# A change to a kernel

A Trainium2 kernel in raw Bass. Each change is traced through the code before it is run; then its result is given, and at the end why.

## The inputs

From the reference program:

~~~python
kernel_name = 'mk_seq_postln_d1_jaxref_r4_63a783'
_drawn_inputs = setup_inputs
def setup_inputs(seed: int=0):
    np.random.seed(seed)
    _w = jnp.asarray
    def _L0_attn_setup():
        import jax, jax.numpy as jnp
        import numpy as np
        import math
        D_MODEL = 256
        NHEAD = 16
        FACTOR = 5
        key = jax.random.key(seed)
        ks = jax.random.split(key, 9)
        d = D_MODEL
        s = 1.0 / math.sqrt(d)
        x = jax.random.normal(ks[0], (2, 512, d), dtype=jnp.float32)
        Wq = jax.random.normal(ks[1], (d, d), dtype=jnp.float32) * s
        bq = jnp.zeros((d,), dtype=jnp.float32)
        Wk = jax.random.normal(ks[2], (d, d), dtype=jnp.float32) * s
        bk = jnp.zeros((d,), dtype=jnp.float32)
        Wv = jax.random.normal(ks[3], (d, d), dtype=jnp.float32) * s
        bv = jnp.zeros((d,), dtype=jnp.float32)
        Wo = jax.random.normal(ks[4], (d, d), dtype=jnp.float32) * s
        bo = jnp.zeros((d,), dtype=jnp.float32)
        return {'x': x, 'Wq': Wq, 'bq': bq, 'Wk': Wk, 'bk': bk, 'Wv': Wv, 'bv': bv, 'Wo': Wo, 'bo': bo}
    _L0_attn_in = _L0_attn_setup()
    def _L0_ffn_setup():
        import jax, jax.numpy as jnp
        import numpy as np
        DIM = 256
        HIDDEN = 768
        SCALE = 1.0 / 127.0
        def _dequant(w_int, dtype):
            return w_int.astype(dtype) * jnp.asarray(SCALE, dtype)
        key = jax.random.key(seed)
        k_x, k_g, k_u, k_d = jax.random.split(key, 4)
        x = jax.random.normal(k_x, (4, 512, DIM), dtype=jnp.float32)
        w_gate = jax.random.randint(k_g, (HIDDEN, DIM), -127, 128, dtype=jnp.int32)
        w_up = jax.random.randint(k_u, (HIDDEN, DIM), -127, 128, dtype=jnp.int32)
        w_down = jax.random.randint(k_d, (DIM, HIDDEN), -127, 128, dtype=jnp.int32)
        return {'x': x, 'w_gate': w_gate, 'w_up': w_up, 'w_down': w_down}
    _L0_ffn_in = _L0_ffn_setup()
    _d = {'L0_attn_x': _L0_attn_in['x'], 'L0_attn_Wq': _L0_attn_in['Wq'], 'L0_attn_bq': _L0_attn_in['bq'], 'L0_attn_Wk': _L0_attn_in['Wk'], 'L0_attn_bk': _L0_attn_in['bk'], 'L0_attn_Wv': _L0_attn_in['Wv'], 'L0_attn_bv': _L0_attn_in['bv'], 'L0_attn_Wo': _L0_attn_in['Wo'], 'L0_attn_bo': _L0_attn_in['bo'], 'L0_ffn_w_gate': _L0_ffn_in['w_gate'], 'L0_ffn_w_up': _L0_ffn_in['w_up'], 'L0_ffn_w_down': _L0_ffn_in['w_down']}
    _x0 = _d['L0_attn_x']
    _d['L0_attn_x'] = jax.random.normal(jax.random.fold_in(jax.random.key(seed), 1), (16, 512, 256), dtype=_x0.dtype)
    del _x0
    return _d
def setup_inputs(seed=0):
    import zlib
    import numpy as np
    out = dict(_drawn_inputs(seed))
    spreads = {'L0_attn_bq': (0.0, 0.1),
     'L0_attn_bk': (0.0, 0.1),
     'L0_attn_bv': (0.0, 0.1),
     'L0_attn_bo': (0.0, 0.1)}
    factors = {}
    for name, (base, spread) in spreads.items():
        noise = np.random.default_rng([zlib.crc32(name.encode()), seed]).standard_normal(out[name].shape)
        drawn = base * np.exp(spread * noise) if base else spread * noise
        out[name] = jnp.asarray(drawn.astype(out[name].dtype))
    for name, factor in factors.items():
        out[name] = (out[name] * factor).astype(out[name].dtype)
    return out
~~~

## The kernel

This version passes the check below. Parts that the changes do not touch are left out, as marked.

~~~python
from contextlib import ExitStack
import numpy as np
import concourse.bass as bass
from concourse import mybir
B, L, DM = 16, 512, 256
H, D = 16, 16
HID = 768
TOP = 31
P = 128
C = DM // P
NT = L // P
HG = P // 32
NG = H // HG
NF = HID // P
VW = 32
PAIRS = H * NT // 2
GP = PAIRS // NG
TILES = 2 * PAIRS
SCALE = float(D) ** -0.5
# ... lines 20 to 37 stand in the diff
        def ps(name, shape):
            return ctx.enter_context(nc.psum_tensor(name, shape, F32))
        def sem(name):
            return ctx.enter_context(nc.semaphore(name))
        ident = sb("ident", [P, P])
        ones = sb("ones", [1, P])
        wqk = [sb(f"w{n}", [P, C, NG, HG, 32]) for n in "qk"]
        bqk = [sb(f"b{n}", [P, NG]) for n in "qk"]
        wv = sb("wv", [P, C, DM])
        wo = sb("wo", [P, C, DM])
        bvr = sb("bvr", [1, DM])
        bor = sb("bor", [1, DM])
        wint = sb("wint", [P, 3, C * HID], I32)
# ... lines 51 to 53 left out
        minus_half = sb("minus_half", [P, NT])
        xTs = sb("xTs", [P, C, L])
        xs = sb("xs", [P, NT, DM])
        QKT = [sb(f"{n}T", [P, NG, L]) for n in "QK"]
        V = sb("V", [P, NT, H, VW])
        ctxs = sb("ctxs", [P, NT, H, D])
        ctxr = sb("ctxr", [P, L])
        rden = sb("rden", [P, NT, HG])
        ctxT = sb("ctxT", [P, C, L])
        res = sb("res", [P, NT, DM])
        stats = sb("stats", [P, NT, 6])
        mv = sb("mv", [P, NT, 2])
        veps = sb("veps", [P, NT])
        rstd = sb("rstd", [P, NT])
        x1 = sb("x1", [P, NT, DM])
        x1T = sb("x1T", [P, C, L])
        th = sb("th", [P, L])
# ... lines 71 to 81 stand in the diff
        S_ps = [ps(f"S_ps{a}", [P, L]) for a in range(2)]
        PT_ps = [ps(f"PT_ps{a}", [P, L]) for a in range(2)]
        ctxT_ps = ps("ctxT_ps", [P, L])
        side_ps = [ps(f"side_ps{a}", [P, L]) for a in range(2)]
        work_ps = ps("work_ps", [P, L])
        w_loaded = sem("w_loaded")
        ffn_loaded = sem("ffn_loaded")
        xT_loaded = sem("xT_loaded")
        x_loaded = sem("x_loaded")
# ... lines 91 to 102 stand in the diff
        keep_done = sem("keep_done")
        p_done = sem("p_done")
        pT_done = sem("pT_done")
        pT_copied = sem("pT_copied")
        pv_done = sem("pv_done")
        raw_copied = sem("raw_copied")
        turned_done = sem("turned_done")
        rden_done = sem("rden_done")
        ctx_taken = sem("ctx_taken")
        ctxT_done = sem("ctxT_done")
# ... lines 113 to 115 left out
        stats_done = sem("stats_done")
        mv_done = sem("mv_done")
        ln_step = sem("ln_step")
        x1_done = sem("x1_done")
        x1T_done = sem("x1T_done")
        x1T_copied = sem("x1T_copied")
        gate_done = sem("gate_done")
        th_done = sem("th_done")
        hg_done = sem("hg_done")
        h_done = sem("h_done")
# ... lines 126 to 132 stand in the diff
            eng.nop(nofuse=True)
        @block.sync
        def _(sp):
            def load_xT(b):
                sp.dma_start(xTs[:, :, :], xT[b].rearrange("(c p) t -> p c t", p=P)).then_inc(xT_loaded, 16)
            def load_x(b):
                sp.dma_start(xs[:, :, :], x[b].rearrange("(n p) d -> p n d", p=P)).then_inc(x_loaded, 16)
# ... lines 140 to 145 stand in the diff
                    sp.dma_start(wqk[w][:, c, :, :, 0:D],
                                 src[c * P:(c + 1) * P, :].rearrange("p (g s d) -> p g s d", g=NG, s=HG)
                                 ).then_inc(w_loaded, 16)
            for w, src in ((0, bq), (1, bk)):
                for i in range(HG):
                    sp.dma_start(bqk[w][32 * i:32 * i + D, :],
                                 src[i]).then_inc(w_loaded, 16)
            sp.dma_start(wv[:, :, :], wvT.rearrange("(c p) n -> p c n", p=P)).then_inc(w_loaded, 16)
            sp.dma_start(bvr[:, :], bv.rearrange("(a n) -> a n", a=1)).then_inc(w_loaded, 16)
            load_x(0)
            def steps(b, last):
                sp.wait_ge(proj_done, b * 12 + 12)
                load_xT(b if last else b + 1)
                sp.wait_ge(res_done, b * 4 - 2)
                load_x(b)
                sp.wait_ge(out_done, b * NT)
                store(b - 1)
            sp.wait_ge(proj_done, 12)
            load_xT(1)
            with sp.Fori(1, B - 1) as b:
                steps(b, False)
            steps(B - 1, True)
            sp.wait_ge(out_done, B * NT)
            store(B - 1)
            sp.wait_ge(stored, 16 * (B + 1))
            sp.wait_ge(xT_loaded, 16 * (B + 1))
        @block.scalar
        def _(act):
            act.dma_start(ident[:, :], ident_in).then_inc(w_loaded, 16)
            act.dma_start(wo[:, :, :], woT.rearrange("(c p) n -> p c n", p=P)).then_inc(ffn_loaded, 16)
            act.dma_start(bor[:, :], bo.rearrange("(a n) -> a n", a=1)).then_inc(ffn_loaded, 16)
            for i, w in enumerate((wgT, wuT, wdT)):
                act.dma_start(wint[:, i, :].rearrange("p (c n) -> p c n", n=w.shape[1]),
                              w.rearrange("(c p) n -> p c n", p=P)).then_inc(ffn_loaded, 16)
            def project_copy(G, grp, what):
                act.wait_ge(proj_done, 3 * G + what + 1)
                if what < 2:
                    nc.scalar.activation(QKT[what][:, grp, :], work_ps[:, :], ACT.Identity,
                                         bias=bqk[what][:, grp:grp + 1]).then_inc(proj_copied, 1)
                else:
# ... lines 186 to 197 stand in the diff
                    if k % GP == CTX_SLOT and not (first and k < GP) and not (rest and k >= GP):
# ... lines 199 to 221 stand in the diff
                        for i in range(2):
                            act.wait_ge(ctxT_done, b * 2 - 1 + i)
                            nc.scalar.activation(ctxT[:, :, i * 2 * P:(i + 1) * 2 * P]
                                                 .rearrange("p c (n t) -> p n c t", n=2),
                                                 side_ps[i][:, :].rearrange("p (n c t) -> p n c t", n=2, c=C),
                                                 ACT.Copy).then_inc(ctxT_copied, 1)
                    if k == X1_T:
                        for i in range(2):
                            act.wait_ge(x1T_done, b * 2 - 1 + i)
                            nc.scalar.activation(x1T[:, :, i * 2 * P:(i + 1) * 2 * P]
                                                 .rearrange("p c (n t) -> p n c t", n=2),
                                                 side_ps[i][:, :].rearrange("p (n c t) -> p n c t", n=2, c=C),
                                                 ACT.Copy).then_inc(x1T_copied, 1)
                    if k in FFN_SLOTS:
                        act.wait_ge(gate_done, (b - 1) * NF + FFN_SLOTS[k] + 1)
                        nc.scalar.activation(th[:, :], side_ps[0][:, :], ACT.Tanh, scale=0.5).then_inc(th_done, 1)
            act.wait_ge(consts_done, 3)
            act.wait_ge(w_loaded, 16 * N_W + 16)
# ... lines 240 to 247 stand in the diff
            slots(B, False, True)
        @block.tensor
        def _(pe):
            def project_products(grp, what):
                if what < 2:
                    for c in range(C):
                        mm = nc.tensor.matmul(work_ps[:, :], wqk[what][:, c, grp, :, :].rearrange("p s d -> p (s d)"),
                                              xTs[:, c, :], start=(c == 0), stop=(c == C - 1))
                else:
                    n = HG * D
                    for t in range(NT):
                        o = work_ps[:, t * n:(t + 1) * n]
                        for c in range(C):
                            nc.tensor.matmul(o, xTs[:, c, t * P:(t + 1) * P], wv[:, c, grp * n:(grp + 1) * n],
# ... lines 262 to 287 stand in the diff
                    pe.wait_ge(proj_copied, 3 * G + 3)
                    if not first_group:
                        pe.wait_ge(raw_copied, G)
                pe.wait_ge(pT_copied, T0 + 2)
                for n in range(NT):
                    mm = nc.tensor.matmul(ctxT_ps[32 * strip:32 * strip + VW, q0 * P:(q0 + 2) * P],
                                          V[:, n, grp * HG + strip, :], PT[:, j % 2, :, n * P:(n + 1) * P],
                                          start=(n == 0), stop=(n == NT - 1), tile_position=(0, 32 * strip))
                mm.then_inc(pv_done, 1)
            def turn_context(G):
                pe.wait_ge(raw_copied, G)
                pe.wait_ge(proj_copied, 3 * (G + 3))
                for n in range(NT):
                    tr = nc.tensor.transpose(work_ps[:, n * P:(n + 1) * P], ctxr[:, n * P:(n + 1) * P], ident[:, :])
                tr.then_inc(turned_done, 1)
# ... lines 303 to 328 stand in the diff
                    for i in range(2):
                        for n in range(2):
                            for c in range(C):
                                tr = nc.tensor.transpose(
                                    side_ps[i][:, (n * C + c) * P:(n * C + c + 1) * P],
                                    ctxs[:, 2 * i + n, c * P // D:(c + 1) * P // D, :].rearrange("p h d -> p (h d)"),
                                    ident[:, :])
                        tr.then_inc(ctxT_done, 1)
                if k == OUT_PROJ:
                    for i in range(2):
                        pe.wait_ge(ctxT_copied, b * 2 - 1 + i)
                        for n in range(2):
# ... lines 341 to 345 left out
                            mm = nc.tensor.matmul(o, ones[:, :], bor[:, :], start=False, stop=True)
                        mm.then_inc(oproj_done, 1)
                if k == X1_T:
                    pe.wait_ge(x1_done, b * NT)
                    for i in range(2):
                        for n in range(2):
                            for c in range(C):
                                tr = nc.tensor.transpose(side_ps[i][:, (n * C + c) * P:(n * C + c + 1) * P],
                                                         x1[:, 2 * i + n, c * P:(c + 1) * P], ident[:, :])
                        tr.then_inc(x1T_done, 1)
                if k in FFN_SLOTS:
# ... lines 357 to 361 left out
                    for i, w in enumerate((wg, wu)):
                        for c in range(C):
                            mm = nc.tensor.matmul(side_ps[i][:, :], w[:, c, f * P:(f + 1) * P], x1T[:, c, :],
                                                  start=(c == 0), stop=(c == C - 1))
                    mm.then_inc(gate_done, 1)
                if k == DOWN:
                    pe.wait_ge(h_done, b * NF)
                    for i in range(2):
                        for n in range(2):
                            t = 2 * i + n
                            for f in range(NF):
                                mm = nc.tensor.matmul(side_ps[i][:, n * DM:(n + 1) * DM],
                                                      hT[:, f, t * P:(t + 1) * P], wd[:, f, :],
                                                      start=(f == 0), stop=(f == NF - 1))
                        mm.then_inc(down_done, 1)
# ... lines 377 to 389 stand in the diff
            with pe.Fori(1, B) as b:
                slots(b, False, False)
# ... lines 392 to 418 stand in the diff
                nc.vector.reciprocal(rden[:, :, :], turned[:, :, :, D]).then_inc(rden_done, 1)
                dve.wait_ge(rden_done, G)
                nc.vector.tensor_tensor(ctxs[:, :, grp * HG:(grp + 1) * HG, :], turned[:, :, :, 0:D],
                                        rden[:, :, :].unsqueeze(3).to_broadcast([P, NT, HG, D]),
                                        ALU.mult).then_inc(ctx_taken, 1)
            def residual(b, i, ready, base):
                src = base[:, :, :]
                for h in range(2):
                    dve.wait_ge(ready, b * 2 - 1 + h)
                    nc.vector.tensor_tensor(res[:, 2 * h:2 * h + 2, :],
                                            side_ps[h][:, :].rearrange("p (n d) -> p n d", n=2),
                                            src[:, 2 * h:2 * h + 2, :], ALU.add).then_inc(res_done, 1)
                n0 = (b - 1) * 4 + 2 * i
                for t in range(NT):
                    dve.wait_ge(res_done, n0 + 1 + t // 2)
                    nc.vector.bn_stats(stats[:, t, :], res[:, t, :]).then_inc(stats_done, 1)
                for t in range(NT):
                    wait_apart(dve, stats_done, (b - 1) * 2 * NT + i * NT + t + 1)
                    nc.vector.bn_aggr(mv[:, t, :], stats[:, t, :]).then_inc(mv_done, 1)
            def slots(b, first, rest):
# ... lines 439 to 449 stand in the diff
                        continue
                    if k == OUT_PROJ:
                        dve.wait_ge(x_loaded, b * 16)
                        residual(b, 0, oproj_done, xs)
                    if k - 1 in FFN_SLOTS:
                        n = (b - 1) * NF + FFN_SLOTS[k - 1] + 1
                        dve.wait_ge(th_done, n)
                        nc.vector.scalar_tensor_tensor(out=hgs[:, :], in0=th[:, :], scalar=1.0, in1=side_ps[0][:, :],
                                                       op0=ALU.add, op1=ALU.mult).then_inc(hg_done, 1)
                        dve.wait_ge(hg_done, n)
                        nc.vector.scalar_tensor_tensor(out=hT[:, FFN_SLOTS[k - 1], :], in0=hgs[:, :], scalar=0.5,
                                                       in1=side_ps[1][:, :], op0=ALU.mult,
                                                       op1=ALU.mult).then_inc(h_done, 1)
                    if k == DOWN:
# ... lines 464 to 469 stand in the diff
            nc.vector.memset(V[:, :, :, D:D + 1], 1.0).then_inc(consts_done, 1)
            slots(0, True, False)
            with dve.Fori(1, B) as b:
                slots(b, False, False)
# ... lines 474 to 492 stand in the diff
                wait_apart(pool, mv_done, (n + 1) * NT)
                nc.gpsimd.tensor_scalar(veps[:, :], mv[:, :, 1], EPS, None, ALU.add).then_inc(ln_step, 1)
                pool.wait_ge(ln_step, 2 * n + 1)
                nc.gpsimd.tensor_tensor(rstd[:, :], veps[:, :], minus_half[:, :], ALU.pow).then_inc(ln_step, 1)
                wait_apart(pool, ln_step, 2 * n + 2)
                for t in range(NT):
                    nc.gpsimd.tensor_scalar(dst[:, t, :], res[:, t, :], mv[:, t, 0:1], rstd[:, t:t + 1],
                                            ALU.subtract, ALU.mult).then_inc(done, 1)
# ... lines 501 to 513 stand in the diff
                        layer_norm(b, 0, x1, x1_done)
                    if k == DOWN + 1:
# ... lines 516 to 521 stand in the diff
                nc.gpsimd.tensor_scalar(w[:, :, :].rearrange("p a n -> p (a n)"), wint[:, i, :], DEQ, None,
                                        ALU.mult).then_inc(deq_done, 1)
            slots(0, True, False)
# ... lines 525 to 531 stand in the diff
    from concourse.bass_utils import run_bass_kernel_spmd as _run
    laid_out = {
        "xT": L0_attn_x.transpose(0, 2, 1), "x": L0_attn_x,
        "wqT": L0_attn_Wq.T, "wkT": L0_attn_Wk.T, "wvT": L0_attn_Wv.T, "woT": L0_attn_Wo.T,
        "bq": L0_attn_bq.reshape(NG, HG, D).transpose(1, 2, 0), "bk": L0_attn_bk.reshape(NG, HG, D).transpose(1, 2, 0),
# ... lines 537 to 542 stand in the diff
    for name in _INS:
        a = np.ascontiguousarray(laid_out[name])
        arrays[f"in_{name}"] = a
        args.append(nc.dram_tensor(f"in_{name}", a.shape, mybir.dt.from_np(a.dtype), kind="ExternalInput").ap())
    out = nc.dram_tensor("out", (B, L, DM), F32, kind="ExternalOutput").ap()
    build(nc, *args, out)
    r = _run(nc, [arrays], core_ids=[0])
    return r.results[0]["out"]
~~~

## The check

Each version is built for the chip and then run in the instruction-level simulator with its race detector on. The run must end, and the outputs must be finite and agree with the reference within bounds. A version can fail by a data race, a semaphore race, a deadlock, NaN or inf, wrong values, a read of memory that it has not written, or a refusal by the build. The simulator fills memory that was never written with NaN and refuses most reads of bytes that still belong to an earlier tile. The race detector takes semaphore waits and drains, with what follows from them, as order. Queue order serves between TensorE's matmuls and transposes, except in the row-tile case below; on another engine it does not order a compute instruction's write after an earlier compute instruction's read, whatever the distance. It also counts as data races, when nothing orders them, two engines on one PSUM bank and 32-partition quadrant, reads included; two matmuls from different row tiles of one tiling mode into one bank and quadrant; and two Pool instructions in which different Q7 cores both read or both write the same 16 partitions, the cores being counted from each operand's start partition. A wait on an engine's compute instruction covers its earlier compute instructions. Most reads of SBUF or PSUM bytes last written under another tensor's name are refused, padding included.

## Change 1, to the kernel above

~~~diff
--- before.py
+++ after.py
@@ -20,18 +20,34 @@
 DEQ = float(np.float32(1.0 / 127.0))
 EPS = 1e-5
 GONE = -3.0e38
-CTX_T, OUT_PROJ, X1_T, FFN0, DOWN = 3, 4, 6, 7, 19
+Z = 1.8
+ABS_TO_SD = float(np.sqrt(np.pi / 2))
+NB = 8
+BW = L // NB
+NC = NB * 8
+RANKS = 24
+LEAST = TOP - RANKS
+REMOVE = -1.0e30
+FINISH = 1
+CHECK = 2
+PROB = 3
+TURN = 4
+PV = 5
+CTX_T, OUT_PROJ, X1_T, FFN0, DOWN = 6, 7, 9, 10, 22
 FFN_SLOTS = {FFN0 + 2 * f: f for f in range(NF)}
-PROJ_SLOTS = {3: 0, 4: 1, 5: 2}
-CTX_SLOT = 2
+CTX_SLOT = PV
+PROJ_SLOTS = {6: (0,), 7: (1, 2)}
 F32 = mybir.dt.float32
 I32 = mybir.dt.int32
+BF16 = mybir.dt.bfloat16
 ALU = mybir.AluOpType
 ACT = mybir.ActivationFunctionType
 def pair_place(j):
     grp, r = divmod(j, GP)
     return grp, r // 2, 2 * (r % 2)
-def build(nc, xT, x, wqT, wkT, wvT, woT, bq, bk, bv, bo, wgT, wuT, wdT, ident_in, out):
+def due(lag, k, first, rest):
+    return (k >= lag and not rest) or (k < lag and not first)
+def build(nc, xT, x, wqT, wkT, wvT, woT, bq, bk, bv, bo, wgT, wuT, wdT, ident_in, ranks_in, out):
     with ExitStack() as ctx:
         def sb(name, shape, dt=F32):
             return ctx.enter_context(nc.sbuf_tensor(name, shape, dt))
@@ -71,11 +87,31 @@
         hgs = sb("hgs", [P, L])
         hT = sb("hT", [P, NF, L])
         outs = sb("outs", [P, NT, DM])
-        S = sb("S", [P, 4, 2, L])
-        W = sb("W", [P, 2, L])
-        top = sb("top", [P, 4, 2, 32])
+        S = sb("S", [P, 8, 2, L])
+        W = sb("W", [P, L])
+        above = sb("above", [P, 2, L], BF16)
+        remove = sb("remove", [P, P], BF16)
+        junk = sb("junk", [P, 2, L], BF16)
+        ssum = sb("ssum", [P, 2, 2])
+        sabs = sb("sabs", [P, 2, 2])
+        cnt = sb("cnt", [P, 2, 2])
+        mean = sb("mean", [P, 2])
+        guess = sb("guess", [P, 2])
+        top = sb("top", [P, 4, 2, 8])
+        cand = sb("cand", [P, 2, 2, NB, 8])
+        left = sb("left", [P, 2, NC])
+        best = sb("best", [P, 2, RANKS])
+        hit = sb("hit", [P, 2, RANKS])
+        counts = sb("counts", [P, RANKS])
+        hidden = sb("hidden", [P, 2])
+        flag = sb("flag", [P, 2, 3, 2])
+        flag_i = sb("flag_i", [1, 4], I32)
+        onesc = sb("onesc", [P, 1])
+        thr = sb("thr", [P, 4, 2])
+        gtop = sb("gtop", [P, 32])
+        limit = sb("limit", [P, 8, 2])
         nmax = sb("nmax", [P, 4, 2])
-        E = sb("E", [P, 2, 2, L])
+        E = sb("E", [P, 4, 2, L])
         keep = sb("keep", [P, 2, L])
         Pm = sb("Pm", [P, 2, 2, L])
         PT = sb("PT", [P, 2, 2, L])
@@ -91,12 +127,22 @@
         pads_zero = sem("pads_zero")
         consts_done = sem("consts_done")
         deq_done = sem("deq_done")
+        remove_set = sem("remove_set")
         proj_done = sem("proj_done")
         proj_copied = sem("proj_copied")
         scores_done = sem("scores_done")
         s_copied = sem("s_copied")
         max_done = sem("max_done")
         dve_step = sem("dve_step")
+        general_step = sem("general_step")
+        abs_done = sem("abs_done")
+        mask_done = sem("mask_done")
+        y_done = sem("y_done")
+        cnt_done = sem("cnt_done")
+        y_used = sem("y_used")
+        flag_done = sem("flag_done")
+        flag_summed = sem("flag_summed")
+        flag_copied = sem("flag_copied")
         thr_done = sem("thr_done")
         nmax_done = sem("nmax_done")
         exp_done = sem("exp_done")
@@ -126,7 +172,7 @@
         down_done = sem("down_done")
         out_done = sem("out_done")
         stored = sem("stored")
-        N_W = 14
+        N_W = 15
         block = ctx.enter_context(nc.Block())
         def wait_apart(eng, s, value):
             eng.wait_ge(s, value)
@@ -140,6 +186,7 @@
             def store(b):
                 sp.dma_start(out[b].rearrange("(n p) d -> p n d", p=P), outs[:, :, :]).then_inc(stored, 16)
             load_xT(0)
+            sp.dma_start(counts[:, :], ranks_in).then_inc(w_loaded, 16)
             sp.wait_ge(pads_zero, 4)
             for w, src in ((0, wqT), (1, wkT)):
                 for c in range(C):
@@ -186,12 +233,23 @@
                     nc.scalar.activation(V[:, :, grp * HG:(grp + 1) * HG, 0:D],
                                          work_ps[:, 0:NT * HG * D].rearrange("p (n h d) -> p n h d", n=NT, h=HG),
                                          ACT.Copy).then_inc(proj_copied, 1)
-            def copy_scores(T0, j, buffers_used):
-                for a in range(2):
-                    act.wait_ge(scores_done, T0 + a + 1)
-                    if buffers_used:
-                        act.wait_ge(p_done, T0 + a - 7)
-                    nc.scalar.activation(S[:, j % 4, a, :], S_ps[a][:, :], ACT.Copy).then_inc(s_copied, 1)
+            def scores_and_sums(T, k, first):
+                for a in range(2):
+                    act.wait_ge(scores_done, T + a + 1)
+                    if not (first and k < 8):
+                        act.wait_ge(p_done, T + a - 15)
+                    nc.scalar.activation(S[:, k % 8, a, :], S_ps[a][:, :], ACT.Copy,
+                                         accum_out=ssum[:, k % 2, a:a + 1]).then_inc(s_copied, 1)
+                    if not (first and k < 1):
+                        act.wait_ge(cnt_done, T + a - 1)
+                    nc.scalar.activation(junk[:, a, :], S_ps[a][:, :], ACT.Abs,
+                                         accum_out=sabs[:, k % 2, a:a + 1]).then_inc(abs_done, 1)
+            def count_above(T, k):
+                for a in range(2):
+                    act.wait_ge(mask_done, T + a + 1)
+                    act.wait_ge(abs_done, T + a + 1)
+                    nc.scalar.activation(junk[:, a, :], above[:, a, :], ACT.Copy,
+                                         accum_out=cnt[:, k % 2, a:a + 1]).then_inc(cnt_done, 1)
             def slots(b, first, rest):
                 for k in range(PAIRS):
                     T = b * TILES + 2 * k
@@ -199,23 +257,30 @@
                         act.wait_ge(pv_done, b * PAIRS + k - CTX_SLOT)
                         nc.scalar.activation(ctxr[:, :], ctxT_ps[:, :], ACT.Copy).then_inc(raw_copied, 1)
                     if not rest:
-                        copy_scores(T + 2, k + 1, not (first and k + 1 < 4))
+                        scores_and_sums(T, k, first)
+                    if due(CHECK, k, first, rest):
+                        act.wait_ge(flag_summed, b * PAIRS + k - CHECK + 1)
+                        nc.scalar.activation(flag_i[0:1, 2 * (k % 2):2 * (k % 2) + 2], PT_ps[0][0:1, 0:2],
+                                             ACT.Copy).then_inc(flag_copied, 1)
+                    if not rest:
+                        count_above(T, k)
                         for a in range(2):
-                            act.wait_ge(nmax_done, T + a + 1)
-                            if not (first and k < 2):
-                                act.wait_ge(p_done, T + a - 3)
-                            nc.scalar.activation(E[:, k % 2, a, :], S[:, k % 4, a, :], ACT.Exp,
+                            act.wait_ge(nmax_done, b * PAIRS + k + 1)
+                            if not (first and k < 4):
+                                act.wait_ge(p_done, T + a - 7)
+                            nc.scalar.activation(E[:, k % 4, a, :], S[:, k % 8, a, :], ACT.Exp,
                                                  bias=nmax[:, k % 4, a:a + 1], scale=SCALE).then_inc(exp_done, 1)
-                    if (k == 0 and not first) or (k > 0 and not rest):
+                    if due(TURN, k, first, rest):
                         for a in range(2):
-                            act.wait_ge(pT_done, T - 2 + a + 1)
-                            if not (first and k < 3):
-                                act.wait_ge(pv_done, b * PAIRS + k - 2)
-                            nc.scalar.activation(PT[:, (k - 1) % 2, a, :], PT_ps[a][:, :],
+                            act.wait_ge(pT_done, T - 2 * TURN + a + 1)
+                            if not (first and k < TURN + 2):
+                                act.wait_ge(pv_done, b * PAIRS + k - TURN - 1)
+                            nc.scalar.activation(PT[:, (k - TURN) % 2, a, :], PT_ps[a][:, :],
                                                  ACT.Copy).then_inc(pT_copied, 1)
                     if not rest and k % GP in PROJ_SLOTS:
                         m = k // GP
-                        project_copy(b * NG + m + 3, (m + 3) % NG, PROJ_SLOTS[k % GP])
+                        for what in PROJ_SLOTS[k % GP]:
+                            project_copy(b * NG + m + 3, (m + 3) % NG, what)
                     if first:
                         continue
                     if k == CTX_T:
@@ -240,8 +305,6 @@
             for G in range(3):
                 for what in range(3):
                     project_copy(G, G, what)
-                if G == 0:
-                    copy_scores(0, 0, False)
             slots(0, True, False)
             with act.Fori(1, B) as b:
                 slots(b, False, False)
@@ -262,26 +325,41 @@
                                              start=(c == 0), stop=False)
                         mm = nc.tensor.matmul(o, ones[:, :], bvr[:, grp * n:(grp + 1) * n], start=False, stop=True)
                 mm.then_inc(proj_done, 1)
-            def scores(T0, G, j, used):
-                grp, strip, q0 = pair_place(j)
-                if j % GP == 0:
+            def scores(T, G, k, first):
+                grp, strip, q0 = pair_place(k)
+                if k % GP == 0:
                     pe.wait_ge(proj_copied, 3 * G + 2)
                 for a in range(2):
-                    if used:
-                        pe.wait_ge(s_copied, T0 + a - 1)
+                    if not (first and k == 0):
+                        pe.wait_ge(y_used, T + a - 1)
                     lo = 32 * strip
                     q = (q0 + a) * P
                     nc.tensor.matmul(S_ps[a][:, :], QKT[0][lo:lo + D, grp, q:q + P], QKT[1][lo:lo + D, grp, :],
                                      start=True, stop=True, tile_position=(lo, 0)).then_inc(scores_done, 1)
-            def transposes(T0, j, used):
-                for a in range(2):
-                    pe.wait_ge(p_done, T0 + a + 1)
-                    if used:
-                        pe.wait_ge(pT_copied, T0 + a - 1)
-                    for n in range(NT):
-                        tr = nc.tensor.transpose(PT_ps[a][:, n * P:(n + 1) * P],
-                                                 Pm[:, j % 2, a, n * P:(n + 1) * P], ident[:, :])
-                    tr.then_inc(pT_done, 1)
+            def remove_above(T):
+                for a in range(2):
+                    pe.wait_ge(mask_done, T + a + 1)
+                    pe.wait_ge(abs_done, T + a + 1)
+                    nc.tensor.matmul(S_ps[a][:, :], remove[:, :], above[:, a, :], start=False, stop=True,
+                                     skip_group_check=True).then_inc(y_done, 1)
+            def sum_flags(n, k, first):
+                pe.wait_ge(flag_done, n + 1)
+                if not (first and k < 5):
+                    pe.wait_ge(pT_copied, 2 * n - 4)
+                for i in range(3):
+                    mm = nc.tensor.matmul(PT_ps[0][0:1, 0:2], onesc[:, :], flag[:, k % 2, i, :],
+                                          start=(i == 0), stop=(i == 2))
+                mm.then_inc(flag_summed, 1)
+            def turn(T0, n, j, a, first, k):
+                pe.wait_ge(p_done, T0 + a + 1)
+                if not (first and k == TURN):
+                    pe.wait_ge(pT_copied, T0 + a - 1)
+                if a == 0:
+                    pe.wait_ge(flag_copied, n)
+                for i in range(NT):
+                    tr = nc.tensor.transpose(PT_ps[a][:, i * P:(i + 1) * P],
+                                             Pm[:, j % 2, a, i * P:(i + 1) * P], ident[:, :])
+                tr.then_inc(pT_done, 1)
             def values(T0, G, j, first_group):
                 grp, strip, q0 = pair_place(j)
                 if j % GP == 0:
@@ -303,26 +381,36 @@
             def slots(b, first, rest):
                 for k in range(PAIRS):
                     T = b * TILES + 2 * k
+                    n = b * PAIRS + k
                     if not rest:
-                        nj = (k + 1) % PAIRS
-                        scores(T + 2, b * NG + (k + 1) // GP, nj, True)
-                    if (k < 2 and not first) or (k >= 2 and not rest):
-                        j = (k - 2) % PAIRS
-                        values(T - 4, b * NG + (k - 2) // GP, j, first and k == 2)
+                        scores(T, b * NG + k // GP, k, first)
+                    if due(CHECK, k, first, rest):
+                        sum_flags(n - CHECK, k, first)
+                    if rest:
+                        flags_out = b * PAIRS - 1 + min(k, 1)
+                    else:
+                        flags_out = n - CHECK + 1
+                    if due(TURN, k, first, rest):
+                        turn(T - 2 * TURN, flags_out, (k - TURN) % PAIRS, 0, first, k)
+                    if not rest:
+                        remove_above(T)
+                    if due(TURN, k, first, rest):
+                        turn(T - 2 * TURN, flags_out, (k - TURN) % PAIRS, 1, first, k)
+                    if due(PV, k, first, rest):
+                        values(T - 2 * PV, b * NG + (k - PV) // GP, (k - PV) % PAIRS, first and k == PV)
                     if k % GP == CTX_SLOT and not (first and k < GP) and not (rest and k >= GP):
                         turn_context(b * NG + k // GP)
                     if not rest and k % GP in PROJ_SLOTS:
-                        m, what = k // GP, PROJ_SLOTS[k % GP]
-                        if what == 0 and not (first and m == 0):
-                            pe.wait_ge(ctx_taken, b * NG + m)
-                        if what == 0:
-                            pe.wait_ge(xT_loaded, (b + 1 + (m > 0)) * 16)
-                        pe.wait_ge(proj_copied, (b * NG + m + 3) * 3 + what)
-                        project_products((m + 3) % NG, what)
+                        m = k // GP
+                        for what in PROJ_SLOTS[k % GP]:
+                            if what == 0:
+                                if not (first and m == 0):
+                                    pe.wait_ge(ctx_taken, b * NG + m)
+                                pe.wait_ge(xT_loaded, (b + 1 + (m > 0)) * 16)
+                            pe.wait_ge(proj_copied, (b * NG + m + 3) * 3 + what)
+                            project_products((m + 3) % NG, what)
                     if not first:
                         tail(b, k)
-                    if (k == 0 and not first) or (k > 0 and not rest):
-                        transposes(T - 2, (k - 1) % PAIRS, not (first and k == 1))
             def tail(b, k):
                 if k == CTX_T:
                     pe.wait_ge(ctx_taken, b * NG)
@@ -377,13 +465,12 @@
             pe.wait_ge(consts_done, 3)
             pe.wait_ge(w_loaded, 16 * N_W + 16)
             pe.wait_ge(xT_loaded, 16)
+            pe.wait_ge(remove_set, 2)
             for G in range(3):
                 for what in range(3):
                     if G + what:
                         pe.wait_ge(proj_copied, 3 * G + what)
                     project_products(G, what)
-                if G == 0:
-                    scores(0, 0, 0, False)
             slots(0, True, False)
             pe.wait_ge(ffn_loaded, 16 * 5)
             pe.wait_ge(deq_done, 3)
@@ -392,27 +479,98 @@
             slots(B, False, True)
         @block.vector
         def _(dve):
-            def search(T0, U0, j):
-                buf = top[:, j % 4, :, :]
-                for r in range(4):
+            steps = [0]
+            def mark(ins):
+                ins.then_inc(dve_step, 1)
+                steps[0] += 1
+                return steps[0]
+            def row_max(T, k, a):
+                wait_apart(dve, s_copied, T + a + 1)
+                nc.vector.max(top[:, k % 4, a, :], S[:, k % 8, a, :]).then_inc(max_done, 1)
+            def finish(T, k, between):
+                c, sorted_to = k % 2, [0, 0]
+                for r in range(3):
                     for a in range(2):
+                        src = cand[:, c, a, :, :].rearrange("p g e -> p (g e)") if r == 0 else left[:, a, :]
                         if r == 0:
-                            wait_apart(dve, s_copied, T0 + a + 1)
-                            nc.vector.max(buf[:, a, 0:8], S[:, j % 4, a, :]).then_inc(max_done, 1)
-                            continue
-                        dve.wait_ge(dve_step, U0 + 4 * r - 2 + a - 1)
-                        mx = nc.vector.max(buf[:, a, 8 * r:8 * r + 8], W[:, a, :])
-                        mx.then_inc(dve_step, 1) if r < 3 else mx.then_inc(thr_done, 1)
-                    if r == 3:
+                            wait_apart(dve, y_used, T + a + 1)
+                        else:
+                            dve.wait_ge(dve_step, sorted_to[a])
+                        sorted_to[a] = mark(nc.vector.max(best[:, a, 8 * r:8 * r + 8], src))
+                    if r == 2:
+                        between(2)
                         break
                     for a in range(2):
-                        if r == 0:
-                            wait_apart(dve, max_done, T0 + a + 1)
-                        else:
-                            dve.wait_ge(dve_step, U0 + 4 * r + a - 1)
-                        nc.vector.match_replace(out=W[:, a, :], in_to_replace=buf[:, a, 8 * r:8 * r + 8],
-                                                in_values=(S[:, j % 4, a, :] if r == 0 else W[:, a, :]),
-                                                imm_value=GONE).then_inc(dve_step, 1)
+                        src = cand[:, c, a, :, :].rearrange("p g e -> p (g e)") if r == 0 else left[:, a, :]
+                        dve.wait_ge(dve_step, sorted_to[a])
+                        sorted_to[a] = mark(nc.vector.match_replace(
+                            out=left[:, a, :], in_to_replace=best[:, a, 8 * r:8 * r + 8], in_values=src,
+                            imm_value=GONE))
+                    between(r)
+                h = mark(nc.vector.tensor_reduce(hidden[:, :], cand[:, c, :, :, 7], mybir.AxisListType.X, ALU.max))
+                for a in range(2):
+                    dve.wait_ge(cnt_done, T + a + 1)
+                    dve.wait_ge(dve_step, sorted_to[a])
+                    sorted_to[a] = mark(nc.vector.scalar_tensor_tensor(
+                        out=hit[:, a, :], in0=counts[:, :], scalar=cnt[:, c, a:a + 1], in1=best[:, a, :],
+                        op0=ALU.is_equal, op1=ALU.mult, accum_out=thr[:, k % 4, a:a + 1]))
+                mark(nc.vector.tensor_scalar(flag[:, c, 0, :], cnt[:, c, :], float(LEAST), None, ALU.is_lt))
+                mark(nc.vector.tensor_scalar(flag[:, c, 1, :], cnt[:, c, :], float(TOP), None, ALU.is_ge))
+                between(3)
+                dve.wait_ge(dve_step, max(steps[0], h))
+                nc.vector.tensor_tensor(flag[:, c, 2, :], hidden[:, :], thr[:, k % 4, :],
+                                        ALU.is_gt).then_inc(flag_done, 1)
+            def split(T, k, first, step):
+                if step < 2:
+                    row_max(T, k, step)
+                if step == 2:
+                    dve.wait_ge(abs_done, T + 2)
+                    m = mark(nc.vector.tensor_scalar(mean[:, :], ssum[:, k % 2, :], 1.0 / L, None, ALU.mult))
+                    dve.wait_ge(dve_step, m)
+                    g = mark(nc.vector.scalar_tensor_tensor(out=guess[:, :], in0=sabs[:, k % 2, :],
+                                                            scalar=Z * ABS_TO_SD / L, in1=mean[:, :],
+                                                            op0=ALU.mult, op1=ALU.add))
+                    split.guess = g
+                if step == 3:
+                    for a in range(2):
+                        if not (first and k == 0):
+                            dve.wait_ge(cnt_done, T + a - 1)
+                            dve.wait_ge(y_done, T + a - 1)
+                        dve.wait_ge(dve_step, split.guess)
+                        nc.vector.tensor_scalar(above[:, a, :], S[:, k % 8, a, :], guess[:, a:a + 1], None,
+                                                ALU.is_ge).then_inc(mask_done, 1)
+            def candidates(T, k):
+                for a in range(2):
+                    wait_apart(dve, y_done, T + a + 1)
+                    for g in range(NB):
+                        mx = nc.vector.max(cand[:, k % 2, a, g, :], S_ps[a][:, g * BW:(g + 1) * BW])
+                    mx.then_inc(y_used, 1)
+            def general(j, a):
+                dve.drain()
+                dve.sem_clear(general_step)
+                n = 0
+                for r in range(4):
+                    src = S[:, j % 8, a, :] if r == 0 else W[:, :]
+                    if r:
+                        dve.wait_ge(general_step, n)
+                    nc.vector.max(gtop[:, 8 * r:8 * r + 8], src).then_inc(general_step, 1)
+                    n += 1
+                    dve.wait_ge(general_step, n)
+                    if r < 3:
+                        nc.vector.match_replace(out=W[:, :], in_to_replace=gtop[:, 8 * r:8 * r + 8], in_values=src,
+                                                imm_value=GONE).then_inc(general_step, 1)
+                        n += 1
+                nc.vector.tensor_copy(thr[:, j % 4, a:a + 1], gtop[:, TOP - 1:TOP]).then_inc(general_step, 1)
+                dve.wait_ge(general_step, n + 1)
+                dve.drain()
+            def check(n, k):
+                j = (k - CHECK) % PAIRS
+                wait_apart(dve, flag_copied, n + 1)
+                for a in range(2):
+                    flagged = dve.value_load(flag_i[0:1, 2 * (k % 2) + a:2 * (k % 2) + a + 1], min_val=0, max_val=3 * P)
+                    with dve.If(flagged > 0):
+                        general(j, a)
+                nc.vector.tensor_copy(limit[:, j % 8, :], thr[:, j % 4, :]).then_inc(thr_done, 1)
             def normalise(grp, G):
                 turned = work_ps[:, :].rearrange("p (n h v) -> p n h v", n=NT, h=HG)
                 dve.wait_ge(turned_done, G)
@@ -439,11 +597,22 @@
                 if not first:
                     dve.drain()
                     dve.sem_clear(dve_step)
+                steps[0] = 0
                 for k in range(PAIRS):
                     T = b * TILES + 2 * k
                     m = k // GP
+                    def between(step):
+                        if not rest:
+                            split(T, k, first, step)
+                    if due(FINISH, k, first, rest):
+                        finish(T - 2, (k - FINISH) % PAIRS, between)
+                    else:
+                        for step in range(4):
+                            between(step)
+                    if due(CHECK, k, first, rest):
+                        check(b * PAIRS + k - CHECK, k)
                     if not rest:
-                        search(T, 10 * k, k)
+                        candidates(T, k)
                     if k % GP == CTX_SLOT and not (first and m == 0) and not (rest and m > 0):
                         normalise((m + 3) % NG, b * NG + m)
                     if first:
@@ -464,6 +633,7 @@
                         residual(b, 1, down_done, x1)
             for t in (*wqk, *bqk):
                 nc.vector.memset(t[:], 0.0).then_inc(pads_zero, 1)
+            nc.vector.memset(onesc[:, :], 1.0)
             nc.vector.memset(ones[:, :], 1.0).then_inc(consts_done, 1)
             nc.vector.memset(V[:, :, :, D:VW], 0.0).then_inc(consts_done, 1)
             dve.wait_ge(consts_done, 2)
@@ -474,19 +644,19 @@
             slots(B, False, True)
         @block.gpsimd
         def _(pool):
-            def probabilities(T0, j, first, k):
-                for a in range(2):
-                    wait_apart(pool, thr_done, T0 + a + 1)
-                    if not (first and k < 2):
+            def probabilities(T0, n, j, first, k):
+                for a in range(2):
+                    wait_apart(pool, thr_done, n + 1)
+                    if not (first and k == PROB):
                         wait_apart(pool, p_done, T0 + a - 1)
-                    nc.gpsimd.tensor_scalar(keep[:, a, :], S[:, j % 4, a, :], top[:, j % 4, a, TOP - 1:TOP], None,
+                    nc.gpsimd.tensor_scalar(keep[:, a, :], S[:, j % 8, a, :], limit[:, j % 8, a:a + 1], None,
                                             ALU.is_ge).then_inc(keep_done, 1)
                 for a in range(2):
                     pool.wait_ge(keep_done, T0 + a + 1)
                     pool.wait_ge(exp_done, T0 + a + 1)
-                    if not (first and k < 3):
+                    if not (first and k < PROB + 2):
                         pool.wait_ge(pT_done, T0 + a - 3)
-                    nc.gpsimd.tensor_tensor(Pm[:, j % 2, a, :], E[:, j % 2, a, :], keep[:, a, :],
+                    nc.gpsimd.tensor_tensor(Pm[:, j % 2, a, :], E[:, j % 4, a, :], keep[:, a, :],
                                             ALU.mult).then_inc(p_done, 1)
             def layer_norm(b, i, dst, done):
                 n = (b - 1) * 2 + i
@@ -501,13 +671,12 @@
             def slots(b, first, rest):
                 for k in range(PAIRS):
                     T = b * TILES + 2 * k
-                    if (k == 0 and not first) or (k > 0 and not rest):
-                        probabilities(T - 2, (k - 1) % PAIRS, first, k)
                     if not rest:
-                        for a in range(2):
-                            wait_apart(pool, max_done, T + a + 1)
-                            nc.gpsimd.tensor_scalar(nmax[:, k % 4, a:a + 1], top[:, k % 4, a, 0:1], -SCALE, None,
-                                                    ALU.mult).then_inc(nmax_done, 1)
+                        wait_apart(pool, max_done, T + 2)
+                        nc.gpsimd.tensor_scalar(nmax[:, k % 4, :], top[:, k % 4, :, 0], -SCALE, None,
+                                                ALU.mult).then_inc(nmax_done, 1)
+                    if due(PROB, k, first, rest):
+                        probabilities(T - 2 * PROB, b * PAIRS + k - PROB, (k - PROB) % PAIRS, first, k)
                     if first:
                         continue
                     if k == OUT_PROJ + 1:
@@ -516,6 +685,10 @@
                         pool.wait_ge(stored, 16 * b)
                         layer_norm(b, 1, outs, out_done)
             nc.gpsimd.memset(minus_half[:, :], -0.5)
+            nc.gpsimd.memset(remove[:, :], 0.0).then_inc(remove_set, 1)
+            pool.wait_ge(remove_set, 1)
+            nc.gpsimd.affine_select(out=remove[:, :], in_=remove[:, :], compare_op=ALU.not_equal, fill=REMOVE,
+                                    base=0, pattern=[[-1, P]], channel_multiplier=1).then_inc(remove_set, 1)
             nc.gpsimd.memset(outs[:, :, :], 0.0).then_inc(stored, 16)
             pool.wait_ge(ffn_loaded, 16 * 5)
             for i, w in enumerate((wg, wu, wd)):
@@ -525,7 +698,7 @@
             with pool.Fori(1, B) as b:
                 slots(b, False, False)
             slots(B, False, True)
-_INS = ["xT", "x", "wqT", "wkT", "wvT", "woT", "bq", "bk", "bv", "bo", "wgT", "wuT", "wdT", "ident"]
+_INS = ["xT", "x", "wqT", "wkT", "wvT", "woT", "bq", "bk", "bv", "bo", "wgT", "wuT", "wdT", "ident", "ranks"]
 def kernel(L0_attn_x, L0_attn_Wq, L0_attn_bq, L0_attn_Wk, L0_attn_bk, L0_attn_Wv, L0_attn_bv, L0_attn_Wo,
            L0_attn_bo, L0_ffn_w_gate, L0_ffn_w_up, L0_ffn_w_down):
     import concourse.bacc as _bacc
@@ -537,6 +710,7 @@
         "bv": L0_attn_bv, "bo": L0_attn_bo,
         "wgT": L0_ffn_w_gate.T, "wuT": L0_ffn_w_up.T, "wdT": L0_ffn_w_down.T,
         "ident": np.eye(P, dtype=np.float32),
+        "ranks": np.tile(np.arange(TOP - 1, LEAST - 1, -1, dtype=np.float32), (P, 1)),
     }
     nc = _bacc.Bacc("TRN2", target_bir_lowering=False, num_devices=1)
     arrays, args = {}, []
~~~

### Trace

1. Diff by hunk.
   - Constants: slots move (CTX_T 6, OUT_PROJ 7, X1_T 9, FFN0 10, DOWN 22), lags FINISH 1 to PV 5, input `ranks`.
   - Buffers: S 8 slots, E 4; new above, remove, junk, sums, cand, left, best, flag, thr, limit. New semaphores; N_W 15.
   - sync: load of `counts`. scalar: copy and abs sums, flag copy, count, later lags.
   - tensor: `remove_above` into S_ps, `sum_flags` into PT_ps[0], `turn`.
   - vector: `finish`, `split`, `candidates`, `general`, `check`. gpsimd: one nmax per pair, PROB lag, `remove` set up.

2. Space. S grows 16 KiB, E 8, above and junk 4, cand and the rest about 2, and W shrinks 2. The tensors printed, with three 6 KiB dequantised weights assumed for the omitted names, come to about 202 KiB, against the roughly 208 KiB that the Trainium skill gives as usable. The omitted lines 51 to 53 keep this from being exact. PSUM keeps its eight banks.

3. Is the threshold right? `counts` holds 30 down to 7, so `is_equal` with cnt selects rank 30-cnt of what is left, which is the 31st value overall. cnt below 7 or at least 31 is flagged, and a block whose 8th value exceeds thr is flagged. A tie at thr hides nothing larger. Fallback `general` takes gtop[30]. In the products, `remove` is diagonal -1e30 and `above` is 0 or 1, so kept scores gain zero and stay bit-equal to S; `hit` sums zeros and one value. The result is exact.

4. Does the removal accumulate? The score matmul has `start=True` on the whole bank, 128 partitions by 512 columns, so the written-bits are set and `start=False` adds, as the Trainium skill's PSUM page states. `remove_above` waits `mask_done` and `abs_done` T+a+1, so both ACT reads are over. The mask follows the score copy, so the two matmuls of different row tiling are ordered by semaphores. The next scores wait `y_used` T+a-1: at k=3, T=6, values 5 and 6, the two tiles of pair 2. Closed.

5. Initial data. w_loaded: 4 weight loads, 8 biases, wv, bvr, ident, counts make 16; 16*15+16 = 256. DVE's read of `counts` follows `s_copied`, after ACT's wait. `onesc` is set before the `consts_done` memsets on DVE and PE waits 3. `remove` gets memset, wait 1, affine_select; PE waits 2.

6. PT_ps[0] is shared by flags and transposes. At k, `sum_flags(n-2)` waits pT_copied 2n'-4: k=5 gives 2, pair 0, turned in slot 4. For k=3 and 4 of the first batch that wait is skipped; could the flag copy of slot 2 still be reading? scores(3) on PE waited y_used 6, from candidates(2), behind check(0) on DVE, which waited flag_copied 1. Ordered. `turn` a=0 waits flag_copied n-1, covering this slot's copy. In the rest, slot 0 waits 511, slot 1 waits 512, and pT_copied 1016 covers pair 507.

7. Same-engine reuse on DVE, where queue order does not protect.
   - `cand[k%2]`: its readers in finish, max, match_replace and the reduce, are marked; `wait_ge(dve_step, max(steps[0], h))` covers them before the next candidates on that slot.
   - `left`, `best`, `hit`: the same wait.
   - `hidden` and `flag[2]` belong to an instruction that only bumps flag_done. Does the next finish overwrite `hidden` early? It begins with `y_used` of candidates issued after that instruction, and such a wait covers earlier ones.
   - `above`: cnt_done and y_done T+a-1. `mean`: split.guess was waited on. `guess`: y_done follows the mask.
   - `limit[j%8]`: s_copied for j followed p_done of pair j-8.
   - `general`: drains at both ends, counted waits between.

8. ACT reuse. `junk`: abs waits cnt_done T+a-1, count waits abs_done T+a+1. `ssum[k%2]` and `sabs`: scores_done depends on y_used of k-1, behind the mean and guess of k-2. `cnt[k%2]`: mask_done of k lies behind finish(k-2). S: p_done T+a-15 is pair k-8. E: T+a-7 is pair k-4. `flag_i` parity slot: behind y_used of k-1 and check of slot k-2; in the rest, flag_done of pairs 510 and 511 gives the same order.

9. Pool and turning. thr_done now counts pairs: n+1 with n=b*32+k-3. Pm waits T0+a-3, pair j-2. PT waits pv_done b*32+k-5, pair k-6. nmax[k%4] is rewritten after max_done, behind s_copied, behind exp of k-4. top[k%4] is rewritten after s_copied, behind exp of k-4, which waited for nmax.

10. Deadlock, slot k. PE: scores (DVE k-1), sum_flags (finish(k-2), slot k-1), turn 0 (p_done k-4 in Pool slot k-1, flag copy in ACT slot k), remove (mask). ACT reaches its flag copy needing only scores and cnt of k-1. DVE's finish(k-1) and split need ACT sums; check needs the flag copy; candidates need y_done. ACT's count needs the mask, which precedes check on DVE. There is no cycle. Slot 7: PE product 2 waits for copy 1, and ACT slot 7 needs PE only up to turn 1 for that.

11. Group changes. Slot 13: raw copy waits pv_done 8 (pair 7, slot 12); values(8) wait raw_copied 1; turn_context waits proj_copied 12, reached in slot 7. V of group 0 is rewritten in slot 15 after slot 12. V of group 3 is rewritten in slot 7, after pair 31's values in slot 4. For b≥1, ctx_taken b*4 comes in slot 5, before CTX_T 6. xTs reload waits proj_done 12b+12, after slot 7. The tail keeps its spacing, shifted by 3.

12. `dve_step` is cleared after a drain once per batch, and only DVE waits on it; the Python count restarts at 0 in every body. `split.guess` and `sorted_to` do not cross a batch. `general_step` likewise is cleared after a drain inside the `If`.

13. Operands. Pool touches SBUF only; DVE max reads one PSUM tensor of 64 columns; ACT writes flag_i int32 in SBUF. The flag sum stays within 384. How the builder takes `skip_group_check`, `accum_out` and `value_load` is not something the Trainium skill says.

14. Forecast: nothing traced fails. The riskiest access is the `sum_flags` write to PT_ps[0] at k=3 and 4 with its wait skipped; `pe.wait_ge(y_used, T + a - 1)` closes it through check's flag_copied wait. A pass is expected, with builder argument checks as the remaining risk.

Verdict before the run: it passes the check (chance of passing: 80 in 100).

### Result

The version passed the check.

## Why change 1 passed

A near version deadlocked:

~~~text
DeadlockException: Deadlock detected!
simulate(): machine quiescent with 14 timeline(s) still parked — deadlock:
  Core 0: PE waits for ACT, ACT waits for PE.
  The program has branches, so an instruction said to be still to come may never run.
  Core 0: PE is stuck at I-5290 (Matmult, kernel.py:360): flag_copied (Sem122) is 511 and must be >= 512. ACT I-2405 (Activation, kernel.py:263) would add 1, but comes 4 instructions after I-2399, where ACT is stuck.
[cut]
~~~

From that version to this one:

~~~diff
--- before.py
+++ after.py
@@ -388,5 +388,5 @@
                         sum_flags(n - CHECK, k, first)
                     if rest:
-                        flags_out = b * PAIRS + min(k, 1)
+                        flags_out = b * PAIRS - 1 + min(k, 1)
                     else:
                         flags_out = n - CHECK + 1
~~~

In the last call, `slots(B, False, True)`, no new pairs start, so `flags_out` has its own formula. In slot 0 `sum_flags` sums pair 510 and ACT's flag copy brings `flag_copied` to 511. Pair 511 is summed only in slot 1, which brings it to 512, the final total.

`flags_out = b * PAIRS - 1 + min(k, 1)` gives 511 in slot 0 and 512 from slot 1 on. That is exactly the flag copy that must leave `PT_ps[0]` before the transposes overwrite it.

The near version, `b * PAIRS + min(k, 1)`, asks for 512 in slot 0 and later 513, a value no increment reaches. The message shows the first: PE stuck with `flag_copied` at 511, needing 512. The increment due is ACT's I-2405, behind I-2399 where ACT is stuck. I-2399 is likely the slot 0 copy of `PT_ps`, which waits `pT_done` from the transposes PE is holding. PE cannot reach `sum_flags` of slot 1 either.

The rule comes from the code and the message: on in-order queues a wait may ask only for increments that need nothing queued behind it. In the other calls `n - CHECK + 1` keeps this, for example 3 in slot 4 of the first batch.

On a chip. No chip run of this version is shown, and a pass in the simulator leaves that open.

The trace in hindsight. The pass was forecast for sound reasons. Step 6 decided it: 511 in slot 0 and 512 in slot 1 of the last call, matched to the copies of pairs 510 and 511.

Step 10 is false in "needing only scores and cnt of k-1": from slot 8 of the first batch ACT's score copy also waits `p_done` T+a-15 (pair k-8), and in slots with `k % GP == CTX_SLOT` the raw copy first waits `pv_done`. Those pairs are older, so no cycle follows. Its "needs PE only up to turn 1 for that" in slot 7 is too narrow as well: copy 1 itself waits `proj_done` of product 1, which PE issues before it waits for copy 1, so that closes no cycle either. Step 10 also leaves the last call to step 6, where the near version hung.

The space total in step 2 rested on left-out lines, and step 13 left open how the builder takes `skip_group_check`, `accum_out` and `value_load`. The result settles these doubts for the build.

To carry over. When a software pipeline gets a separate drain call with its own wait formula, recount its first slots against what the producer has issued by then. One too many closes a cycle between two in-order queues.
